# A change to a kernel

A Trainium2 kernel in Tile for eight cores. Each change is traced through the code before it is run; then its result is given, and at the end why.

## The inputs

From the reference program:

~~~python
kernel_name = 'mk_prb_d1_jaxref_r8_47fc06'
~~~

The reference program's inputs, by name, type and shape, before any split over the cores:

~~~text
L0_attn_hidden_states: bfloat16 [1, 1024, 256]
L0_attn_Wq_down: bfloat16 [64, 256]
L0_attn_bq_down: bfloat16 [64]
L0_attn_Wkv_down: bfloat16 [64, 256]
L0_attn_bkv_down: bfloat16 [64]
L0_attn_Wq_up: bfloat16 [128, 64]
L0_attn_bq_up: bfloat16 [128]
L0_attn_Wk_up: bfloat16 [128, 64]
L0_attn_bk_up: bfloat16 [128]
L0_attn_Wv_up: bfloat16 [256, 64]
L0_attn_bv_up: bfloat16 [256]
L0_attn_Wo: bfloat16 [256, 256]
L0_attn_bo: bfloat16 [256]
L0_ffn_router_w: bfloat16 [8, 256]
L0_ffn_gate_up_proj: bfloat16 [8, 256, 1024]
L0_ffn_down_proj: bfloat16 [8, 512, 256]
L0_ffn_shared_gate_w: bfloat16 [256, 512]
L0_ffn_shared_up_w: bfloat16 [256, 512]
L0_ffn_shared_down_w: bfloat16 [512, 256]
~~~

## The kernel

This version passes the check below.

~~~python
import numpy as np
import ml_dtypes
from contextlib import ExitStack
import concourse.bass as bass
import concourse.tile as tile
from concourse import mybir
BF = mybir.dt.bfloat16
F32 = mybir.dt.float32
ALU = mybir.AluOpType
ACT = mybir.ActivationFunctionType
AX = mybir.AxisListType
ENG = mybir.EngineType
bf16 = ml_dtypes.bfloat16
P = 128
NT = 8
H = 256
CAP = 64
SHIFT = 50.0
def input_shard_spec():
    return {}
def _consts():
    ident = np.eye(P, dtype=np.float32)
    tri = np.triu(np.ones((P, P), np.float32), 1)
    iota = np.broadcast_to(np.arange(256, dtype=np.float32), (P, 256))
    cpc = np.concatenate([tri, iota], 1).astype(bf16)
    inv = 1.0 / 10000.0 ** (np.arange(0, 64, 2, dtype=np.float64) / 64)
    inv = np.concatenate([inv, inv])
    tok = (np.arange(P)[None, :] * NT + np.arange(NT)[:, None]).astype(np.float64)
    ang = tok[None] * inv[:, None, None]
    c, s = np.cos(ang), np.sin(ang)
    rk = np.zeros((P, 2, NT, P), np.float32)
    for h in range(4):
        r = slice(32 * h, 32 * h + 16)
        r2 = slice(32 * h + 16, 32 * h + 32)
        d = slice(16 * h, 16 * h + 16)
        rk[r, 0], rk[r2, 0] = c[d], s[d]
        rk[r, 1], rk[r2, 1] = s[d], c[d]
    ct, sn = c.transpose(2, 1, 0), s.transpose(2, 1, 0)
    rq = np.stack([ct, sn, sn, ct], 2)
    return ident.astype(bf16), cpc, rk.astype(bf16), np.ascontiguousarray(rq).astype(bf16)
def kernel(tc, ins, outs):
    nc = tc.nc
    x_d = ins["L0_attn_hidden_states"]
    out = outs[0]
    id_np, cpc_np, rk_np, rq_np = _consts()
    id_d = nc.inline_tensor(id_np, name="identc")
    cpc_d = nc.inline_tensor(cpc_np, name="cpc")
    rk_d = nc.inline_tensor(rk_np, name="ropek")
    rq_d = nc.inline_tensor(rq_np, name="ropeq")
    eio_d = nc.inline_tensor(np.tile(np.arange(8, dtype=np.float32), (P, 2)), name="eiota")
    hof_d = nc.inline_tensor(np.array([[0.0], [256.0]], np.float32), name="halfoff")
    with ExitStack() as st:
        sb = st.enter_context(tc.sbuf_pool(name="sb", bufs=1))
        wk = st.enter_context(tc.sbuf_pool(name="wk", bufs=2))
        th_pool = st.enter_context(tc.sbuf_pool(name="thp", bufs=4))
        pt_pool = st.enter_context(tc.sbuf_pool(name="ptp", bufs=16))
        sc_ps = st.enter_context(tc.psum_pool(name="scps", bufs=2))
        ms_ps = st.enter_context(tc.psum_pool(name="msps", bufs=3))
        av_ps = st.enter_context(tc.psum_pool(name="avps", bufs=1))
        def T(shape, dt, name):
            return sb.tile(shape, dt, name=name)
        def ms(shape, dt, name):
            return ms_ps.tile(shape, dt, tag="ms", name=name)
        def flat(t):
            return t[:].rearrange("p a b -> p (a b)")
        V, A, G, PE = nc.vector, nc.scalar, nc.gpsimd, nc.tensor
        xap = x_d[0].rearrange("(p t) h -> p t h", t=NT)
        main = tc.block(schedule_with_timeline_sim=True)
        main.__enter__()
        x_sb = T([P, NT, H], BF, "x_sb")
        identt = T([P, P], BF, "ident_sb")
        ident = identt[:]
        cpc = T([P, 384], BF, "cpc_sb")
        tri, iota = cpc[:, 0:128], cpc[:, 128:384]
        ones = T([P, P], BF, "ones")
        warm = T([P, 512], BF, "warm")
        nhalf = T([P, 6], F32, "nhalf")
        dum = T([P, 2], F32, "dum")
        floor = T([1, 512], BF, "floor")
        V.memset(warm[:], 0.0)
        V.memset(dum[:], 0.0)
        V.memset(floor[:], 0.0)
        V.memset(floor[:, 0:272].rearrange("o (h d) -> o h d", d=17)[:, :, 16:17], 1e-36)
        V.memset(nhalf[:], -0.5)
        V.memset(ones[:], 1.0)
        qz = T([P, 2, 4, 2, 16], BF, "qz")
        V.memset(qz[:], 0.0)
        wu = T([P, 4, 64], BF, "wu")
        wdn = T([64, 2, H], BF, "wdn")
        bur = T([1, 2, P], BF, "bur")
        bdn = T([64, 2], BF, "bdn")
        bup = T([P, 2], BF, "bup")
        A.dma_start(out=identt[:], in_=id_d[:, :])
        A.dma_start(out=x_sb[:, 0:2, :], in_=xap[:, 0:2, :])
        A.dma_start(out=wdn[:, 0, :], in_=ins["L0_attn_Wkv_down"][:, :])
        G.dma_start(out=wu[:, 0, :], in_=ins["L0_attn_Wk_up"][:, :])
        G.dma_start(out=wu[:, 3, :], in_=ins["L0_attn_Wq_up"][:, :])
        G.dma_start(out=bdn[:, 1:2], in_=ins["L0_attn_bq_down"][:].unsqueeze(1))
        G.dma_start(out=bur[:, 1, :], in_=ins["L0_attn_bq_up"].rearrange("(o d) -> o d", o=1))
        G.dma_start(out=wu[:, 1:3, :], in_=ins["L0_attn_Wv_up"].rearrange("(c p) l -> p c l", p=P))
        pid = nc.sync.partition_id()
        half = pid % 2
        par = (pid + 9 - half * 2) % 8
        xm = T([P, 2, H], BF, "xm")
        x_own = xm[:, 0, :]
        nc.sync.dma_start(out=xm[:, 0:1, :], in_=xap[:, bass.ds(pid, 1), :])
        nc.sync.dma_start(out=wdn[:, 1, :], in_=ins["L0_attn_Wq_down"][:, :])
        A.activation(dum[:, 1:2], dum[:, 0:1], ACT.Exp)
        vaug = T([P, NT, 16, 17], BF, "vaug")
        V.memset(vaug[:, :, :, 16:17], 1.0)
        nc.sync.dma_start(out=bdn[:, 0:1], in_=ins["L0_attn_bkv_down"][:].unsqueeze(1))
        nc.sync.dma_start(out=bur[:, 0, :], in_=ins["L0_attn_bk_up"].rearrange("(o d) -> o d", o=1))
        nc.sync.dma_start(out=x_sb[:, 2:4, :], in_=xap[:, 2:4, :])
        nc.sync.dma_start(out=x_sb[:, 4:8, :], in_=xap[:, 4:8, :])
        ropeq = T([P, 4, 64], BF, "ropeq")
        rope = T([P, 2, NT * P], BF, "rope")
        nc.sync.dma_start(out=xm[:, 1:2, :], in_=xap[:, bass.ds(par, 1), :])
        wr = T([8, H], BF, "wr")
        nc.sync.dma_start(out=wr[:], in_=ins["L0_ffn_router_w"][:, :])
        nc.sync.dma_start(out=cpc[:], in_=cpc_d[:, :])
        eiota = T([P, 2, 8], F32, "eiota_sb")
        nc.sync.dma_start(out=flat(eiota), in_=eio_d[:, :])
        hof = T([P, 1], F32, "hof")
        nc.sync.dma_start(out=hof[:], in_=hof_d[bass.ds(half, 1), :].partition_broadcast(P))
        nc.sync.dma_start(out=ropeq[:].unsqueeze(1), in_=rq_d[:, bass.ds(pid, 1), :, :])
        nc.sync.dma_start(out=rope[:], in_=rk_d.rearrange("p a t q -> p a (t q)"))
        wg = [T([P, 2, 1024], BF, f"wg{e}") for e in range(4)]
        wd = [T([P, 4, H], BF, f"wd{e}") for e in range(4)]
        wsd = T([P, 4, H], BF, "wsd")
        wo = T([P, 2, H], BF, "wo")
        bo = T([1, H], BF, "bo")
        wsg = T([P, 2, 2, 512], BF, "wsg")
        nc.sync.dma_start(out=bup[:], in_=ins["L0_attn_bv_up"].rearrange("(c p) -> p c", p=P))
        nc.sync.dma_start(out=bo[:], in_=ins["L0_attn_bo"].rearrange("(o d) -> o d", o=1))
        for e in range(4):
            nc.sync.dma_start(
                out=wg[e][:],
                in_=ins["L0_ffn_gate_up_proj"].rearrange("e (c p) f -> p (e c) f", p=P)[
                    :, bass.ds(half * 8 + e * 2, 2), :
                ],
            )
        for e in range(4):
            nc.sync.dma_start(
                out=wd[e][:],
                in_=ins["L0_ffn_down_proj"].rearrange("e (c p) h -> p (e c) h", p=P)[
                    :, bass.ds(half * 16 + e * 4, 4), :
                ],
            )
        nc.sync.dma_start(out=wo[:], in_=ins["L0_attn_Wo"].rearrange("(c p) i -> p c i", p=P))
        nc.sync.dma_start(
            out=wsg[:, :, 0, :], in_=ins["L0_ffn_shared_gate_w"].rearrange("(c p) f -> p c f", p=P)
        )
        nc.sync.dma_start(
            out=wsg[:, :, 1, :], in_=ins["L0_ffn_shared_up_w"].rearrange("(c p) f -> p c f", p=P)
        )
        nc.sync.dma_start(
            out=wsd[:], in_=ins["L0_ffn_shared_down_w"].rearrange("(c p) h -> p c h", p=P)
        )
        vpid = nc.vector.partition_id()
        vpar = (vpid + 9 - (vpid % 2) * 2) % 8
        order = ExitStack()
        acc = av_ps.tile([P, 512], F32, tag="av", name="acc")
        av1 = acc[:, 0:136].rearrange("p (h d) -> p h d", d=17)
        av2 = acc[:, 136:272].rearrange("p (h d) -> p h d", d=17)
        lgp = acc[:, 272:296].rearrange("p (a b) -> p a b", a=3)
        cum = acc[:, 296:320].rearrange("p (a b) -> p a b", a=3)
        okp = acc[0:1, 320:336]
        bvp = acc[:, 336:338]
        kc = acc[:, 338:339]
        def dummy(n, cols=512):
            for _ in range(n):
                PE.matmul(acc[:, 0:cols], lhsT=warm[:, 0:128], rhs=warm[:, 0:cols], start=True, stop=True)
        def filler(n, cols=128, gate=None):
            for _ in range(n):
                PE.matmul(
                    acc[:, 384 : 384 + cols], lhsT=warm[:, 0:128],
                    rhs=(warm if gate is None else gate)[:, 0:cols],
                    start=False, stop=False, skip_group_check=True,
                )
        def accum(dst, lhsT, rhs):
            PE.matmul(dst, lhsT=lhsT, rhs=rhs, start=False, stop=False, skip_group_check=True)
        stats = T([P, 10, 6], F32, "stats")
        mv = T([P, 10, 2], F32, "mv")
        rstd = T([P, 10], F32, "rstd")
        xn = T([P, 10, H], BF, "xn")
        def src(t):
            return x_sb[:, t, :] if t < 8 else xm[:, t - 8, :]
        def stat(t):
            V.bn_stats(stats[:, t, :], src(t))
        def rs(t0, n):
            for t in range(t0, t0 + n):
                V.bn_aggr(mv[:, t, :], stats[:, t, :])
            V.tensor_scalar(rstd[:, t0 : t0 + n], mv[:, t0 : t0 + n, 1], 1e-5, None, ALU.add)
            G.tensor_tensor(rstd[:, t0 : t0 + n], rstd[:, t0 : t0 + n], nhalf[:, 0:n], ALU.pow)
        def norm(t):
            V.tensor_scalar(
                xn[:, t, :], src(t), mv[:, t, 0:1], rstd[:, t : t + 1], ALU.subtract, ALU.mult
            )
        wT = T([64, 512], BF, "wT")
        wc = T([64, H], BF, "wc")
        wst = T([64, 2, 8], F32, "wst")
        kvE = T([P, 2, 384], BF, "kvE")
        qE = T([P, 2, P], BF, "qE")
        q1 = T([P, 2, P], BF, "q1")
        q2 = T([P, 2, P], BF, "q2")
        xT = T([P, NT, 2, P], BF, "xT")
        ktok = T([P, NT, P], BF, "ktok")
        kT = T([P, 3, NT * P], BF, "kT")
        wjunk = T([64, H], BF, "wjunk")
        def transp(p):
            xp = ms([P, 2, 2, P], BF, "xp")
            for k in range(2):
                for c in range(2):
                    PE.transpose(xp[:, k, c, :], x_sb[:, 2 * p + k, c * 128 : (c + 1) * 128], ident)
            return xp
        def rawT(b, tile_):
            for c in range(2):
                PE.transpose(tile_[:, c, :], xm[:, b, c * 128 : (c + 1) * 128], ident)
        kcol = T([P, 1], F32, "kcol")
        bkp = T([1, P], BF, "bkp")
        def kmm(t, dst, lo, hi):
            for c in range(2):
                PE.matmul(dst, lhsT=xT[:, t, c, :], rhs=kvE[:, c, lo:hi], start=c == 0, stop=c == 1)
        def kfin(p, src_ps):
            V.tensor_tensor(
                ktok[:, 2 * p : 2 * p + 2, :], src_ps,
                rstd[:, 2 * p : 2 * p + 2].unsqueeze(2).broadcast_to([P, 2, P]), ALU.mult,
            )
        def kqmm(p):
            kq = ms([P, 2, P], F32, "kq")
            for k in range(2):
                kmm(2 * p + k, kq[:, k, :], 0, 128)
            return kq[:]
        def kbackT(p):
            kp = ms([P, 256], BF, "kp")
            for k in range(2):
                PE.transpose(kp[:, k * 128 : (k + 1) * 128], ktok[:, 2 * p + k, :], ident)
            return kp
        def kTe(p, kp):
            V.tensor_scalar(kT[:, 0, p * 256 : (p + 1) * 256], kp[:], kcol[:], None, ALU.add)
        def vmm(p):
            vp = ms([P, 2, H], F32, "vp")
            for k in range(2):
                kmm(2 * p + k, vp[:, k, :], 128, 384)
            return vp
        def vev(p, vp, ks=(0, 1)):
            for k in ks:
                t = 2 * p + k
                src_ps = vp[:, k, :].rearrange("p (h d) -> p h d", d=16)
                V.tensor_scalar(vaug[:, t, :, 0:16], src_ps, rstd[:, t : t + 1], None, ALU.mult)
        order.enter_context(tc.manual_schedule(engines={ENG.PE, ENG.Activation, ENG.DVE}))
        dummy(6)
        stat(0)
        stat(1)
        stat(8)
        rs(8, 1)
        rs(0, 2)
        xp0 = transp(0)
        V.tensor_copy(xT[:, 0:2], xp0[:])
        A.activation(wjunk[:], wdn[:, 0, :], ACT.Copy, scale=-1.0 / H, accum_out=wst[:, 0, 0:1])
        A.activation(wc[:], wdn[:, 0, :], ACT.Identity, bias=wst[:, 0, 0:1])
        dummy(2, 128)
        wtp = ms([64, 256], BF, "wtp")
        PE.transpose(wtp[:, 0:128], wu[:, 0, :], ident)
        A.copy(
            wT[:, 0:128].rearrange("p (h a i) -> p a h i", h=4, a=2),
            wtp[:, 0:128].rearrange("p (a h i) -> p a h i", a=2, h=4),
        )
        dummy(4, 128)
        G.tensor_copy(
            bkp[:].rearrange("o (h a i) -> o a h i", h=4, a=2),
            bur[:, 0, :].rearrange("o (a h i) -> o a h i", a=2, h=4),
        )
        cb = sc_ps.tile([P, 2, 512], F32, tag="sc", name="cb")
        cb2 = sc_ps.tile([P, 2, 512], F32, tag="sc", name="cb2")
        for c in range(2):
            PE.matmul(
                cb[:, 0, c * 128 : (c + 1) * 128], lhsT=wc[:, c * 128 : (c + 1) * 128],
                rhs=wT[:, 0:128], start=True, stop=True,
            )
        V.tensor_copy(kvE[:, :, 0:128], cb[:, 0, 0:256].rearrange("p (c k) -> p c k", c=2))
        PE.transpose(wtp[:, 128:256], wu[:, 3, :], ident)
        A.copy(wT[:, 384:512], wtp[:, 128:256])
        PE.matmul(acc[:], lhsT=ones[0:1, :], rhs=floor[:], start=True, stop=False, skip_group_check=True)
        for c in range(2):
            PE.matmul(
                cb[:, 1, c * 128 : (c + 1) * 128], lhsT=wdn[:, 1, c * 128 : (c + 1) * 128],
                rhs=wT[:, 384:512], start=True, stop=True,
            )
        A.copy(qE[:], cb[:, 1, 0:256].rearrange("p (c k) -> p c k", c=2))
        norm(8)
        stat(2)
        stat(3)
        kfin(0, kqmm(0))
        rs(2, 2)
        stat(4)
        xop = ms([P, 2, P], BF, "xop")
        for c in range(2):
            PE.transpose(xop[:, c, :], xn[:, 8, c * 128 : (c + 1) * 128], ident)
        xoT = T([P, 2, P], BF, "xoT")
        A.copy(xoT[:], xop[:])
        accum(kc, wT[:, 0:128], bdn[:, 0:1])
        accum(kc, bkp[:], ones[0:1, 0:1])
        A.copy(kcol[:], kc)
        qp = cb2[:, 0, 0:128]
        PE.matmul(
            qp, lhsT=bdn[:, 1:2].broadcast_to([64, P]), rhs=wT[:, 384:512], start=True, stop=False
        )
        PE.matmul(qp, lhsT=ones[0:1, :], rhs=bur[:, 1, :], start=False, stop=False)
        xp1 = transp(1)
        for c in range(2):
            PE.matmul(qp, lhsT=xoT[:, c, :], rhs=qE[:, c, :], start=False, stop=c == 1)
        kp = kbackT(0)
        V.tensor_copy(
            qz[:, 0, :, 0, :], qp[:, 0:64].rearrange("p (h i) -> p h i", h=4)
        )
        A.copy(qz[:, 1, :, 1, :], qp[:, 64:128].rearrange("p (h i) -> p h i", h=4))
        V.tensor_scalar(kT[:, 0, 0:256], kp[:], kcol[:], None, ALU.add)
        V.tensor_copy(xT[:, 2:4], xp1[:])
        xp2 = transp(2)
        qzp = ms([P, 2, P], BF, "qzp")
        for v in range(2):
            PE.transpose(qzp[:, v, :], qz[:, v].rearrange("p h a i -> p (h a i)"), ident)
        A.copy(q1[:], qzp[:])
        A.copy(xT[:, 4:6], xp2[:])
        sps = {}
        def smm(i):
            ph, p, hp = i // 8, (i % 8) // 2, i % 2
            sp = sc_ps.tile([P, 2, 512], F32, tag="sc", name="sp")
            n = 512 if i < 6 else 256
            PE.matmul(sp[:, 0, 0:n], lhsT=warm[:, 0:128], rhs=warm[:, 0:n], start=True, stop=True)
            for k in range(2):
                ck = 2 * p + k
                cs = slice(ck * 128, (ck + 1) * 128)
                for g in range(1 if ph == 0 else 2):
                    for j in range(2):
                        r = slice(32 * (hp * 2 + j), 32 * (hp * 2 + j) + 32)
                        if ph == 0:
                            PE.matmul(
                                sp[:, j, k * 256 : (k + 1) * 256], lhsT=kT[r, 0, cs],
                                rhs=q1[r].rearrange("p g q -> p (g q)"), start=True, stop=True,
                            )
                        else:
                            PE.matmul(
                                sp[:, j, k * 256 + g * 128 : k * 256 + (g + 1) * 128],
                                lhsT=kT[r, 1 + g, cs], rhs=q2[r, g, :], start=True, stop=True,
                            )
            sps[i] = sp
        def scores(i):
            sp = sps.pop(i)
            pt = pt_pool.tile([P, 2, 2, 2, P], BF, name="pt")
            A.activation(
                pt[:].rearrange("p a b c d -> p (a b c d)"), sp[:].rearrange("p a b -> p (a b)"),
                ACT.Exp, scale=0.25, bias=-SHIFT,
            )
            return pt
        def avmm(i, pt, av):
            ph, p, hp = i // 8, (i % 8) // 2, i % 2
            for k in range(2):
                ck = 2 * p + k
                for j in range(2):
                    for g in range(2):
                        hh = g * 4 + hp * 2 + j
                        PE.matmul(
                            av[:, hh, :], lhsT=pt[:, j, k, g, :], rhs=vaug[:, ck, ph * 8 + hh, :],
                            start=False, stop=ck == 7, skip_group_check=True,
                        )
        an = T([P, 2, P], BF, "an")
        anT = T([P, 2, P], BF, "anT")
        ok = T([P, 16], BF, "ok")
        okc = T([P, 1], F32, "okc")
        flag = T([1, 1], mybir.dt.int32, "flag")
        def check(ph, av):
            u = wk.tile([P, 8], F32, name="u")
            V.tensor_scalar(u[:], av[:, :, 16], 1e36, okc[:], ALU.is_lt, ALU.mult)
            V.scalar_tensor_tensor(
                ok[:, ph * 8 : ph * 8 + 8], av[:, :, 16], 1e-30, u[:], ALU.is_gt, ALU.mult
            )
        def avnorm(ph, av):
            rc = wk.tile([P, 8], F32, name="rc")
            V.reciprocal(rc[:], av[:, :, 16])
            V.tensor_tensor(
                an[:, ph, :].rearrange("p (h d) -> p h d", d=16), av[:, :, 0:16],
                rc[:].unsqueeze(2).broadcast_to([P, 8, 16]), ALU.mult,
            )
        def glu(h_out, g_ps, u_ps, n, shp, part=2, th=None):
            if part != 1:
                th = th_pool.tile([P, 512], BF, name="th")
            a = wk.tile([P, 512], BF, name="ga")
            def v(t):
                return t[:, 0:n].rearrange("p (a b) -> p a b", b=shp)
            if part != 1:
                A.activation(v(th), g_ps, ACT.Tanh, scale=0.5)
            if part == 0:
                return th
            V.scalar_tensor_tensor(v(a), v(th), 1.0, g_ps, ALU.add, ALU.mult)
            V.scalar_tensor_tensor(h_out, v(a), 0.5, u_ps, ALU.mult, ALU.mult)
        def krope(g, lo, hi):
            G.tensor_tensor(kT[:, 1 + g, lo:hi], kT[:, 0, lo:hi], rope[:, g, lo:hi], ALU.mult)
        rt = T([P, 2, 4, 2, 16], BF, "rt")
        ta = T([P, 2, 64], BF, "ta")
        tb = T([P, 2, 64], BF, "tb")
        def qrope():
            for d, ab in ((ta, 0), (tb, 1)):
                G.tensor_tensor(
                    d[:].rearrange("p a (h i) -> p a h i", h=4),
                    qz[:, ab, :, ab, :].unsqueeze(1).broadcast_to([P, 2, 4, 16]),
                    ropeq[:, 2 * ab : 2 * ab + 2, :].rearrange("p a (h i) -> p a h i", h=4), ALU.mult,
                )
            def hv(t, k):
                return t[:, k, :].rearrange("p (h i) -> p h i", h=4)
            G.tensor_tensor(rt[:, 0, :, 0, :], hv(ta, 0), hv(tb, 0), ALU.subtract)
            G.tensor_tensor(rt[:, 0, :, 1, :], hv(tb, 0), hv(ta, 0), ALU.subtract)
            G.tensor_tensor(
                rt[:, 1], hv(ta, 1).unsqueeze(2).broadcast_to([P, 4, 2, 16]),
                hv(tb, 1).unsqueeze(2).broadcast_to([P, 4, 2, 16]), ALU.add,
            )
        def qback():
            qrp = ms([P, 2, P], BF, "qrp")
            for g in range(2):
                PE.transpose(qrp[:, g, :], rt[:, g].rearrange("p h a i -> p (h a i)"), ident)
            return qrp
        pts = {}
        kq1 = kqmm(1)
        smm(0)
        smm(1)
        pts[0] = scores(0)
        pts[1] = scores(1)
        stat(5)
        rs(4, 2)
        stat(6)
        kfin(1, kq1)
        kp1 = kbackT(1)
        xp = transp(3)
        stat(7)
        kTe(1, kp1)
        kq2 = kqmm(2)
        rs(6, 2)
        V.tensor_copy(xT[:, 6:8], xp[:])
        kfin(2, kq2)
        smm(2)
        pts[2] = scores(2)
        rtx = ms([P, 2, 264], BF, "rtx")
        for c in range(2):
            PE.transpose(rtx[:, c, 256:264], wr[:, c * 128 : (c + 1) * 128], ident[0:8, 0:8])
        for b in range(2):
            rawT(b, rtx[:, :, b * 128 : (b + 1) * 128])
        stat(9)
        xrT = T([P, 2, 264], BF, "xrT")
        V.tensor_copy(xrT[:], rtx[:])
        kp2 = kbackT(2)
        smm(3)
        kTe(2, kp2)
        kq3 = kqmm(3)
        rs(9, 1)
        kfin(3, kq3)
        for b in range(2):
            for c in range(2):
                accum(lgp[:, b, :], xrT[:, c, b * 128 : (b + 1) * 128], xrT[:, c, 256:264])
        for c in range(2):
            accum(lgp[:, 2, :], ones[:], xrT[:, c, 256:264])
        qrope()
        kp3 = kbackT(3)
        lg = T([P, 3, 8], F32, "lg")
        V.tensor_copy(lg[:], lgp)
        nl = T([P, 2, 8], F32, "nl")
        for b in range(2):
            V.scalar_tensor_tensor(
                nl[:, b, :], lg[:, 2, :], mv[:, 8 + b, 0:1], lg[:, b, :], ALU.mult, ALU.subtract
            )
        kTe(3, kp3)
        krope(0, 0, 512)
        krope(1, 0, 512)
        smm(4)
        wtv = ms([64, 256], BF, "wtv")
        PE.transpose(wtv[:, 0:128], wu[:, 1, :], ident)
        PE.transpose(wtv[:, 128:256], wu[:, 2, :], ident)
        A.copy(wT[:, 128:384], wtv[:])
        pts[3] = scores(3)
        mn = T([P, 2], F32, "mn")
        V.tensor_reduce(mn[:], nl[:], AX.X, ALU.min)
        rk = T([P, 2, 8], F32, "rk")
        V.tensor_tensor(rk[:], nl[:], mn[:].unsqueeze(2).broadcast_to([P, 2, 8]), ALU.is_gt)
        sco = T([P, 2], F32, "sco")
        V.tensor_tensor(sco[:], mn[:], rstd[:, 8:10], ALU.mult)
        V.scalar_tensor_tensor(rk[:], rk[:], 100.0, eiota[:], ALU.mult, ALU.add)
        idx = T([P, 2], F32, "idx")
        V.tensor_reduce(idx[:], rk[:], AX.X, ALU.min)
        sel = T([P, 2, 8], BF, "sel")
        V.tensor_tensor(sel[:], eiota[:], idx[:].unsqueeze(2).broadcast_to([P, 2, 8]), ALU.is_equal)
        vb = ms([P, 512], F32, "vb")
        for c in range(2):
            PE.matmul(
                vb[:, c * 256 : (c + 1) * 256], lhsT=wc[:, c * 128 : (c + 1) * 128],
                rhs=wT[:, 128:384], start=True, stop=True,
            )
        smm(5)
        A.copy(kvE[:, :, 128:384], vb[:].rearrange("p (c k) -> p c k", c=2))
        pts[4] = scores(4)
        A.activation(sco[:], sco[:], ACT.Tanh, scale=-0.5)
        pts[5] = scores(5)
        norm(9)
        for c in range(2):
            accum(bvp[:, c : c + 1], ident, bup[:, c : c + 1])
            accum(bvp[:, c : c + 1], wT[:, 128 + c * 128 : 256 + c * 128], bdn[:, 0:1])
        accum(cum[:, 0, :], tri, sel[:, 0, :])
        accum(cum[:, 1, :], tri, sel[:, 1, :])
        accum(cum[:, 1, :], ones[:], sel[:, 0, :])
        for b in range(2):
            accum(cum[:, 2, :], ones[:], sel[:, b, :])
        vp = vmm(0)
        smm(6)
        pts[6] = scores(6)
        cmx = T([P, 1], F32, "cmx")
        V.tensor_reduce(cmx[:], cum[:, 2, :], AX.X, ALU.max)
        V.tensor_scalar(okc[:], cmx[:], CAP + 0.5, None, ALU.is_lt)
        rnk = T([P, 2, 8], F32, "rnk")
        V.tensor_tensor(rnk[:], cum[:, 0:2, :], sel[:], ALU.mult)
        slot = T([P, 2], F32, "slot")
        V.tensor_reduce(slot[:], rnk[:], AX.X, ALU.add)
        V.scalar_tensor_tensor(slot[:], idx[:], float(CAP), slot[:], ALU.mult, ALU.add)
        V.tensor_scalar(slot[:], slot[:], hof[:], None, ALU.subtract)
        p0 = T([P, 2, 256], BF, "p0")
        for b in range(2):
            V.tensor_scalar(p0[:, b, :], iota, slot[:, b : b + 1], None, ALU.is_equal)
        bv = T([P, 2], BF, "bv")
        V.tensor_copy(bv[:], bvp)
        V.tensor_scalar(sco[:], sco[:], 0.5, 0.5, ALU.mult, ALU.add)
        xs = T([P, 2, H], BF, "xs")
        for b in range(2):
            V.tensor_scalar(xs[:, b, :], xn[:, 8 + b, :], sco[:, b : b + 1], None, ALU.mult)
        qrp = qback()
        krope(0, 512, 1024)
        krope(1, 512, 1024)
        xep = ms([P, 2, 256], F32, "xep")
        for c in range(2):
            for b in range(2):
                PE.matmul(
                    xep[:, c, :], lhsT=xs[:, b, c * 128 : (c + 1) * 128], rhs=p0[:, b, :],
                    start=b == 0, stop=b == 1,
                )
        V.tensor_copy(q2[:], qrp[:])
        vev(0, vp, (0,))
        smm(7)
        pts[7] = scores(7)
        xe = T([P, 2, 256], BF, "xe")
        V.tensor_copy(xe[:], xep[:])
        smm(8)
        vev(0, vp, (1,))
        hr = T([P, 4, 256], BF, "hr")
        def gmm(e):
            gu = ms([P, 2, 4, CAP], F32, "gu")
            for k in range(2):
                for f in range(4):
                    for c in range(2):
                        f0 = k * 512 + f * 128
                        PE.matmul(
                            gu[:, k, f, :], lhsT=wg[e][:, c, f0 : f0 + 128],
                            rhs=xe[:, c, e * CAP : (e + 1) * CAP], start=c == 0, stop=c == 1,
                            skip_group_check=True,
                        )
            return gu
        def gt(gu):
            return glu(None, gu[:, 0], gu[:, 1], 4 * CAP, CAP, 0)
        def gv(e, gu, th):
            glu(hr[:, :, e * CAP : (e + 1) * CAP], gu[:, 0], gu[:, 1], 4 * CAP, CAP, 1, th)
        gu0 = gmm(0)
        t0 = gt(gu0)
        smm(9)
        pts[8] = scores(8)
        gu1 = gmm(1)
        gv(0, gu0, t0)
        t1 = gt(gu1)
        avmm(0, pts[0], av1)
        smm(10)
        pts[9] = scores(9)
        gu2 = gmm(2)
        gv(1, gu1, t1)
        t2 = gt(gu2)
        smm(11)
        pts[10] = scores(10)
        gu3 = gmm(3)
        gv(2, gu2, t2)
        t3 = gt(gu3)
        avmm(1, pts[1], av1)
        vp = vmm(1)
        gv(3, gu3, t3)
        smm(12)
        pts[11] = scores(11)
        p0p = ms([P, 2, 2, P], BF, "p0p")
        for sl in range(2):
            for b in range(2):
                PE.transpose(p0p[:, sl, b, :], p0[:, b, sl * 128 : (sl + 1) * 128], ident)
        p0T = T([P, 2, 2, P], BF, "p0T")
        V.tensor_copy(p0T[:], p0p[:])
        vev(1, vp)
        avmm(2, pts[2], av1)
        ypp = ms([P, 2, H], F32, "ypp")
        y = T([P, 2, H], BF, "y")
        for sl in range(2):
            for f in range(4):
                for e in range(2):
                    ee = 2 * sl + e
                    PE.matmul(
                        ypp[64 * e : 64 * e + 64, sl, :], lhsT=hr[:, f, ee * CAP : (ee + 1) * CAP],
                        rhs=wd[ee][:, f, :], start=f == 0, stop=f == 3, skip_group_check=True,
                        tile_position=(0, 64 * e),
                    )
        smm(13)
        pts[12] = scores(12)
        V.tensor_copy(y[:], ypp[:])
        avmm(3, pts[3], av1)
        vp = vmm(2)
        yp = ms([P, H], F32, "yp")
        for sl in range(2):
            PE.matmul(yp[:], lhsT=p0T[:, sl, 1, :], rhs=y[:, sl, :], start=sl == 0, stop=sl == 1)
        ysend = T([P, H], BF, "ysend")
        V.tensor_copy(ysend[:], yp[:])
        yall = T([P, 8, H], BF, "yall")
        groups = [list(range(8))]
        with tc.collective(replica_groups=groups, shared_outs=[yall[:]], sems=1) as cc:
            inc = cc.remote_dma_broadcast_einops(
                yall[:], ysend[:], remote_sem=cc.sems[0], repeat="R p f -> S p R f"
            )
            cc.wait_inc(cc.sems[0], inc, acquire=[yall[:]])
        smm(14)
        pts[13] = scores(13)
        vev(2, vp)
        vp = vmm(3)
        vev(3, vp)
        avmm(4, pts[4], av1)
        avmm(5, pts[5], av1)
        woT = T([P, 2, H], BF, "woT")
        wop = ms([P, 2, H], BF, "wop")
        for c in range(2):
            for o in range(2):
                PE.transpose(wop[:, c, o * 128 : (o + 1) * 128], wo[:, o, c * 128 : (c + 1) * 128], ident)
        A.copy(woT[:], wop[:])
        smm(15)
        pts[14] = scores(14)
        sgp = ms([P, 4, P], F32, "sgp")
        sup = ms([P, 4, P], F32, "sup")
        for k, dst in ((0, sgp), (1, sup)):
            for f in range(4):
                for c in range(2):
                    PE.matmul(
                        dst[:, f, :], lhsT=wsg[:, c, k, f * 128 : (f + 1) * 128], rhs=xoT[:, c, :],
                        start=c == 0, stop=c == 1,
                    )
        hs = T([P, 4, P], BF, "hs")
        ths = glu(None, sgp[:], sup[:], 512, P, 0)
        pts[15] = scores(15)
        avmm(6, pts[6], av1)
        avmm(7, pts[7], av1)
        glu(hs[:], sgp[:], sup[:], 512, P, 1, ths)
        avnorm(0, av1)
        check(0, av1)
        rowp = ms([1, H], F32, "rowp")
        PE.matmul(rowp[:], lhsT=ones[0:1, 0:1], rhs=bo[:], start=True, stop=False)
        for c in range(2):
            PE.matmul(rowp[:], lhsT=bv[:, c : c + 1], rhs=woT[:, c, :], start=False, stop=c == 1)
        row = T([1, H], BF, "row")
        V.tensor_copy(row[:], rowp[:])
        atp = ms([P, P], BF, "atp")
        PE.transpose(atp[:], an[:, 0, :], ident)
        V.tensor_copy(anT[:, 0, :], atp[:])
        avmm(8, pts[8], av2)
        avmm(9, pts[9], av2)
        avmm(10, pts[10], av2)
        avmm(11, pts[11], av2)
        avmm(12, pts[12], av2)
        avmm(13, pts[13], av2)
        avmm(14, pts[14], av2)
        finp = ms([P, H], F32, "finp")
        fin = finp[:]
        PE.matmul(fin, lhsT=ones[0:1, :], rhs=row[:], start=True, stop=False, skip_group_check=True)
        for sl in range(2):
            accum(fin, p0T[:, sl, 0, :], y[:, sl, :])
        for f in range(4):
            accum(fin, hs[:, f, :], wsd[:, f, :])
        accum(fin, anT[:, 0, :], woT[:, 0, :])
        avmm(15, pts[15], av2)
        avnorm(1, av2)
        check(1, av2)
        accum(okp, ones[:, 0:1], ok[:])
        V.tensor_reduce(flag[:], okp, AX.X, ALU.min)
        atp = ms([P, P], BF, "atp")
        PE.transpose(atp[:], an[:, 1, :], ident)
        V.tensor_copy(anT[:, 1, :], atp[:])
        PE.matmul(fin, lhsT=anT[:, 1, :], rhs=woT[:, 1, :], start=False, stop=True, skip_group_check=True)
        def safe_path():
            for ph in range(2):
                for hh in range(8):
                    g, h = hh // 4, hh % 4
                    r = slice(32 * h, 32 * h + 32)
                    sp = sc_ps.tile([P, 2, 512], F32, tag="sc", name="fsp")
                    for k in range(2):
                        PE.matmul(
                            sp[:, k, :], lhsT=q1[r, g, :] if ph == 0 else q2[r, g, :],
                            rhs=kT[r, 0 if ph == 0 else 1 + g, k * 512 : (k + 1) * 512],
                            start=True, stop=True,
                        )
                    m = wk.tile([P, 1], F32, name="fm")
                    V.tensor_reduce(m[:], flat(sp), AX.X, ALU.max)
                    V.tensor_scalar(m[:], m[:], -0.25, None, ALU.mult)
                    fp = wk.tile([P, 8, P], BF, name="fp")
                    A.activation(flat(fp), flat(sp), ACT.Exp, scale=0.25, bias=m[:])
                    tp = ms([P, 8, P], BF, "ftp")
                    for t in range(NT):
                        PE.transpose(tp[:, t, :], fp[:, t, :], ident)
                    fpT = wk.tile([P, 8, P], BF, name="fpT")
                    V.tensor_copy(fpT[:], tp[:])
                    fav = ms([P, 17], F32, "fav")
                    for t in range(NT):
                        PE.matmul(
                            fav[:], lhsT=fpT[:, t, :], rhs=vaug[:, t, ph * 8 + hh, :],
                            start=t == 0, stop=t == 7,
                        )
                    rc = wk.tile([P, 1], F32, name="frc")
                    V.reciprocal(rc[:], fav[:, 16:17])
                    V.tensor_scalar(
                        an[:, ph, hh * 16 : (hh + 1) * 16], fav[:, 0:16], rc[:], None, ALU.mult
                    )
            fo = ms([P, H], F32, "fo")
            PE.matmul(fo[:], lhsT=ones[0:1, :], rhs=row[:], start=True, stop=False)
            for f in range(4):
                PE.matmul(fo[:], lhsT=hs[:, f, :], rhs=wsd[:, f, :], start=False, stop=False)
            for ph in range(2):
                fat = ms([P, P], BF, "fat")
                PE.transpose(fat[:], an[:, ph, :], ident)
                V.tensor_copy(anT[:, ph, :], fat[:])
                PE.matmul(fo[:], lhsT=anT[:, ph, :], rhs=woT[:, ph, :], start=False, stop=False)
            ss = wk.tile([P, 8], F32, name="fss")
            V.tensor_scalar(ss[:], sel[:, 0, :], sco[:, 0:1], None, ALU.mult)
            for e in range(8):
                nc.sync.dma_start(
                    out=wg[e % 4][:],
                    in_=ins["L0_ffn_gate_up_proj"][e].rearrange("(c p) f -> p c f", p=P),
                )
                nc.sync.dma_start(
                    out=wd[e % 4][:],
                    in_=ins["L0_ffn_down_proj"][e].rearrange("(c p) h -> p c h", p=P),
                )
                fx = wk.tile([P, H], BF, name="fx")
                V.tensor_scalar(fx[:], xn[:, 8, :], ss[:, e : e + 1], None, ALU.mult)
                fxp = ms([P, 2, P], BF, "fxp")
                for c in range(2):
                    PE.transpose(fxp[:, c, :], fx[:, c * 128 : (c + 1) * 128], ident)
                fxT = wk.tile([P, 2, P], BF, name="fxT")
                V.tensor_copy(fxT[:], fxp[:])
                gu = sc_ps.tile([P, 2, 4, P], F32, tag="sc", name="fgu")
                for k in range(2):
                    for f in range(4):
                        for c in range(2):
                            f0 = k * 512 + f * 128
                            PE.matmul(
                                gu[:, k, f, :], lhsT=wg[e % 4][:, c, f0 : f0 + 128],
                                rhs=fxT[:, c, :], start=c == 0, stop=c == 1,
                            )
                fh = wk.tile([P, 4, P], BF, name="fh")
                glu(fh[:], gu[:, 0], gu[:, 1], 512, P)
                for f in range(4):
                    PE.matmul(
                        fo[:], lhsT=fh[:, f, :], rhs=wd[e % 4][:, f, :], start=False,
                        stop=e == 7 and f == 3,
                    )
            V.tensor_tensor(res[:], fo[:], x_own, ALU.add)
        xr = T([P, H], F32, "xr")
        V.tensor_tensor(xr[:].unsqueeze(1), yall[:, bass.ds(vpar, 1), :], xm[:, 0:1, :], ALU.add)
        res = T([P, H], BF, "res")
        V.tensor_tensor(res[:], fin, xr[:], ALU.add)
        order.close()
        main.__exit__(None, None, None)
        good = nc.values_load(flag[0:1, 0:1])
        with tc.If(good < P, preferred_fallthrough_block=False):
            safe_path()
        gat = T([P, 8, H], BF, "gat")
        with tc.collective(replica_groups=groups, shared_outs=[gat[:]], sems=1) as cc:
            inc = cc.remote_dma_broadcast_einops(
                gat[:], res[:], remote_sem=cc.sems[0], repeat="R p f -> S p R f"
            )
            cc.wait_inc(cc.sems[0], inc, acquire=[gat[:]])
        nc.sync.dma_start(out=out[0].rearrange("(p t) h -> p t h", t=NT), in_=gat[:])
~~~

## The check

Each version is built for the chip and then run in the instruction-level simulator with its race detector on. The run must end, and the outputs must be finite and agree with the reference within bounds. A version can fail by a data race, a semaphore race, a deadlock, NaN or inf, wrong values, a read of memory that it has not written, or a refusal by the build. The simulator fills memory that was never written with NaN and refuses most reads of bytes that still belong to an earlier tile. Tile gives a tile its slot at its first write; tiles of one tag take their slots in the order in which the code first writes them, while other ready work may be reordered; a deadlock over slots is found when the kernel is built.

## Change 1, to the kernel above

~~~diff
--- before.py
+++ after.py
@@ -248,7 +248,7 @@
                 t = 2 * p + k
                 src_ps = vp[:, k, :].rearrange("p (h d) -> p h d", d=16)
                 V.tensor_scalar(vaug[:, t, :, 0:16], src_ps, rstd[:, t : t + 1], None, ALU.mult)
-        order.enter_context(tc.manual_schedule(engines={ENG.PE, ENG.Activation, ENG.DVE}))
+        order.enter_context(tc.manual_schedule(engines={ENG.PE, ENG.Activation, ENG.DVE, ENG.Pool}))
         dummy(6)
         stat(0)
         stat(1)
@@ -299,9 +299,13 @@
             PE.transpose(xop[:, c, :], xn[:, 8, c * 128 : (c + 1) * 128], ident)
         xoT = T([P, 2, P], BF, "xoT")
         A.copy(xoT[:], xop[:])
+        wtv = ms([64, 256], BF, "wtv")
+        PE.transpose(wtv[:, 0:128], wu[:, 1, :], ident)
+        PE.transpose(wtv[:, 128:256], wu[:, 2, :], ident)
         accum(kc, wT[:, 0:128], bdn[:, 0:1])
         accum(kc, bkp[:], ones[0:1, 0:1])
         A.copy(kcol[:], kc)
+        A.copy(wT[:, 128:384], wtv[:])
         qp = cb2[:, 0, 0:128]
         PE.matmul(
             qp, lhsT=bdn[:, 1:2].broadcast_to([64, P]), rhs=wT[:, 384:512], start=True, stop=False
@@ -317,6 +321,13 @@
         A.copy(qz[:, 1, :, 1, :], qp[:, 64:128].rearrange("p (h i) -> p h i", h=4))
         V.tensor_scalar(kT[:, 0, 0:256], kp[:], kcol[:], None, ALU.add)
         V.tensor_copy(xT[:, 2:4], xp1[:])
+        vb = ms([P, 512], F32, "vb")
+        for c in range(2):
+            PE.matmul(
+                vb[:, c * 256 : (c + 1) * 256], lhsT=wc[:, c * 128 : (c + 1) * 128],
+                rhs=wT[:, 128:384], start=True, stop=True,
+            )
+        A.copy(kvE[:, :, 128:384], vb[:].rearrange("p (c k) -> p c k", c=2))
         xp2 = transp(2)
         qzp = ms([P, 2, P], BF, "qzp")
         for v in range(2):
@@ -327,7 +338,7 @@
         def smm(i):
             ph, p, hp = i // 8, (i % 8) // 2, i % 2
             sp = sc_ps.tile([P, 2, 512], F32, tag="sc", name="sp")
-            n = 512 if i < 6 else 256
+            n = 512 if i < 14 else 256
             PE.matmul(sp[:, 0, 0:n], lhsT=warm[:, 0:128], rhs=warm[:, 0:n], start=True, stop=True)
             for k in range(2):
                 ck = 2 * p + k
@@ -423,21 +434,21 @@
         pts = {}
         kq1 = kqmm(1)
         smm(0)
+        pts[0] = scores(0)
+        qrope()
+        stat(5)
+        kfin(1, kq1)
+        stat(6)
+        kp1 = kbackT(1)
         smm(1)
-        pts[0] = scores(0)
         pts[1] = scores(1)
-        stat(5)
-        rs(4, 2)
-        stat(6)
-        kfin(1, kq1)
-        kp1 = kbackT(1)
         xp = transp(3)
+        kTe(1, kp1)
         stat(7)
-        kTe(1, kp1)
         kq2 = kqmm(2)
-        rs(6, 2)
+        rs(4, 4)
+        krope(0, 0, 512)
         V.tensor_copy(xT[:, 6:8], xp[:])
-        kfin(2, kq2)
         smm(2)
         pts[2] = scores(2)
         rtx = ms([P, 2, 264], BF, "rtx")
@@ -445,22 +456,22 @@
             PE.transpose(rtx[:, c, 256:264], wr[:, c * 128 : (c + 1) * 128], ident[0:8, 0:8])
         for b in range(2):
             rawT(b, rtx[:, :, b * 128 : (b + 1) * 128])
-        stat(9)
         xrT = T([P, 2, 264], BF, "xrT")
         V.tensor_copy(xrT[:], rtx[:])
+        kq3 = kqmm(3)
+        smm(3)
+        kfin(2, kq2)
+        stat(9)
         kp2 = kbackT(2)
-        smm(3)
-        kTe(2, kp2)
-        kq3 = kqmm(3)
-        rs(9, 1)
-        kfin(3, kq3)
+        pts[3] = scores(3)
         for b in range(2):
             for c in range(2):
                 accum(lgp[:, b, :], xrT[:, c, b * 128 : (b + 1) * 128], xrT[:, c, 256:264])
         for c in range(2):
             accum(lgp[:, 2, :], ones[:], xrT[:, c, 256:264])
-        qrope()
-        kp3 = kbackT(3)
+        kTe(2, kp2)
+        kfin(3, kq3)
+        smm(4)
         lg = T([P, 3, 8], F32, "lg")
         V.tensor_copy(lg[:], lgp)
         nl = T([P, 2, 8], F32, "nl")
@@ -468,15 +479,12 @@
             V.scalar_tensor_tensor(
                 nl[:, b, :], lg[:, 2, :], mv[:, 8 + b, 0:1], lg[:, b, :], ALU.mult, ALU.subtract
             )
+        rs(9, 1)
+        krope(1, 0, 512)
+        kp3 = kbackT(3)
+        pts[4] = scores(4)
         kTe(3, kp3)
-        krope(0, 0, 512)
-        krope(1, 0, 512)
-        smm(4)
-        wtv = ms([64, 256], BF, "wtv")
-        PE.transpose(wtv[:, 0:128], wu[:, 1, :], ident)
-        PE.transpose(wtv[:, 128:256], wu[:, 2, :], ident)
-        A.copy(wT[:, 128:384], wtv[:])
-        pts[3] = scores(3)
+        smm(5)
         mn = T([P, 2], F32, "mn")
         V.tensor_reduce(mn[:], nl[:], AX.X, ALU.min)
         rk = T([P, 2, 8], F32, "rk")
@@ -488,18 +496,9 @@
         V.tensor_reduce(idx[:], rk[:], AX.X, ALU.min)
         sel = T([P, 2, 8], BF, "sel")
         V.tensor_tensor(sel[:], eiota[:], idx[:].unsqueeze(2).broadcast_to([P, 2, 8]), ALU.is_equal)
-        vb = ms([P, 512], F32, "vb")
-        for c in range(2):
-            PE.matmul(
-                vb[:, c * 256 : (c + 1) * 256], lhsT=wc[:, c * 128 : (c + 1) * 128],
-                rhs=wT[:, 128:384], start=True, stop=True,
-            )
-        smm(5)
-        A.copy(kvE[:, :, 128:384], vb[:].rearrange("p (c k) -> p c k", c=2))
-        pts[4] = scores(4)
+        vp = vmm(0)
         A.activation(sco[:], sco[:], ACT.Tanh, scale=-0.5)
         pts[5] = scores(5)
-        norm(9)
         for c in range(2):
             accum(bvp[:, c : c + 1], ident, bup[:, c : c + 1])
             accum(bvp[:, c : c + 1], wT[:, 128 + c * 128 : 256 + c * 128], bdn[:, 0:1])
@@ -508,7 +507,7 @@
         accum(cum[:, 1, :], ones[:], sel[:, 0, :])
         for b in range(2):
             accum(cum[:, 2, :], ones[:], sel[:, b, :])
-        vp = vmm(0)
+        norm(9)
         smm(6)
         pts[6] = scores(6)
         cmx = T([P, 1], F32, "cmx")
@@ -523,15 +522,20 @@
         p0 = T([P, 2, 256], BF, "p0")
         for b in range(2):
             V.tensor_scalar(p0[:, b, :], iota, slot[:, b : b + 1], None, ALU.is_equal)
-        bv = T([P, 2], BF, "bv")
-        V.tensor_copy(bv[:], bvp)
         V.tensor_scalar(sco[:], sco[:], 0.5, 0.5, ALU.mult, ALU.add)
         xs = T([P, 2, H], BF, "xs")
         for b in range(2):
             V.tensor_scalar(xs[:, b, :], xn[:, 8 + b, :], sco[:, b : b + 1], None, ALU.mult)
+        bv = T([P, 2], BF, "bv")
+        V.tensor_copy(bv[:], bvp)
         qrp = qback()
         krope(0, 512, 1024)
         krope(1, 512, 1024)
+        smm(7)
+        pts[7] = scores(7)
+        V.tensor_copy(q2[:], qrp[:])
+        vev(0, vp, (0,))
+        smm(8)
         xep = ms([P, 2, 256], F32, "xep")
         for c in range(2):
             for b in range(2):
@@ -539,13 +543,9 @@
                     xep[:, c, :], lhsT=xs[:, b, c * 128 : (c + 1) * 128], rhs=p0[:, b, :],
                     start=b == 0, stop=b == 1,
                 )
-        V.tensor_copy(q2[:], qrp[:])
-        vev(0, vp, (0,))
-        smm(7)
-        pts[7] = scores(7)
         xe = T([P, 2, 256], BF, "xe")
         V.tensor_copy(xe[:], xep[:])
-        smm(8)
+        pts[8] = scores(8)
         vev(0, vp, (1,))
         hr = T([P, 4, 256], BF, "hr")
         def gmm(e):
@@ -564,37 +564,44 @@
             return glu(None, gu[:, 0], gu[:, 1], 4 * CAP, CAP, 0)
         def gv(e, gu, th):
             glu(hr[:, :, e * CAP : (e + 1) * CAP], gu[:, 0], gu[:, 1], 4 * CAP, CAP, 1, th)
+        smm(9)
         gu0 = gmm(0)
         t0 = gt(gu0)
-        smm(9)
-        pts[8] = scores(8)
+        pts[9] = scores(9)
+        smm(10)
         gu1 = gmm(1)
         gv(0, gu0, t0)
         t1 = gt(gu1)
-        avmm(0, pts[0], av1)
-        smm(10)
-        pts[9] = scores(9)
         gu2 = gmm(2)
         gv(1, gu1, t1)
         t2 = gt(gu2)
+        pts[10] = scores(10)
         smm(11)
-        pts[10] = scores(10)
         gu3 = gmm(3)
         gv(2, gu2, t2)
         t3 = gt(gu3)
+        avmm(0, pts[0], av1)
         avmm(1, pts[1], av1)
+        pts[11] = scores(11)
+        smm(12)
+        pts[12] = scores(12)
         vp = vmm(1)
         gv(3, gu3, t3)
-        smm(12)
-        pts[11] = scores(11)
+        vev(1, vp)
         p0p = ms([P, 2, 2, P], BF, "p0p")
         for sl in range(2):
             for b in range(2):
                 PE.transpose(p0p[:, sl, b, :], p0[:, b, sl * 128 : (sl + 1) * 128], ident)
         p0T = T([P, 2, 2, P], BF, "p0T")
         V.tensor_copy(p0T[:], p0p[:])
-        vev(1, vp)
-        avmm(2, pts[2], av1)
+        smm(13)
+        woT = T([P, 2, H], BF, "woT")
+        wop = ms([P, 2, H], BF, "wop")
+        for c in range(2):
+            for o in range(2):
+                PE.transpose(wop[:, c, o * 128 : (o + 1) * 128], wo[:, o, c * 128 : (c + 1) * 128], ident)
+        A.copy(woT[:], wop[:])
+        pts[13] = scores(13)
         ypp = ms([P, 2, H], F32, "ypp")
         y = T([P, 2, H], BF, "y")
         for sl in range(2):
@@ -606,11 +613,12 @@
                         rhs=wd[ee][:, f, :], start=f == 0, stop=f == 3, skip_group_check=True,
                         tile_position=(0, 64 * e),
                     )
-        smm(13)
-        pts[12] = scores(12)
         V.tensor_copy(y[:], ypp[:])
+        smm(14)
+        pts[14] = scores(14)
+        vp = vmm(2)
+        avmm(2, pts[2], av1)
         avmm(3, pts[3], av1)
-        vp = vmm(2)
         yp = ms([P, H], F32, "yp")
         for sl in range(2):
             PE.matmul(yp[:], lhsT=p0T[:, sl, 1, :], rhs=y[:, sl, :], start=sl == 0, stop=sl == 1)
@@ -623,21 +631,9 @@
                 yall[:], ysend[:], remote_sem=cc.sems[0], repeat="R p f -> S p R f"
             )
             cc.wait_inc(cc.sems[0], inc, acquire=[yall[:]])
-        smm(14)
-        pts[13] = scores(13)
         vev(2, vp)
         vp = vmm(3)
-        vev(3, vp)
-        avmm(4, pts[4], av1)
-        avmm(5, pts[5], av1)
-        woT = T([P, 2, H], BF, "woT")
-        wop = ms([P, 2, H], BF, "wop")
-        for c in range(2):
-            for o in range(2):
-                PE.transpose(wop[:, c, o * 128 : (o + 1) * 128], wo[:, o, c * 128 : (c + 1) * 128], ident)
-        A.copy(woT[:], wop[:])
         smm(15)
-        pts[14] = scores(14)
         sgp = ms([P, 4, P], F32, "sgp")
         sup = ms([P, 4, P], F32, "sup")
         for k, dst in ((0, sgp), (1, sup)):
@@ -649,10 +645,12 @@
                     )
         hs = T([P, 4, P], BF, "hs")
         ths = glu(None, sgp[:], sup[:], 512, P, 0)
+        vev(3, vp)
         pts[15] = scores(15)
+        avmm(4, pts[4], av1)
+        avmm(5, pts[5], av1)
         avmm(6, pts[6], av1)
         avmm(7, pts[7], av1)
-        glu(hs[:], sgp[:], sup[:], 512, P, 1, ths)
         avnorm(0, av1)
         check(0, av1)
         rowp = ms([1, H], F32, "rowp")
@@ -661,9 +659,7 @@
             PE.matmul(rowp[:], lhsT=bv[:, c : c + 1], rhs=woT[:, c, :], start=False, stop=c == 1)
         row = T([1, H], BF, "row")
         V.tensor_copy(row[:], rowp[:])
-        atp = ms([P, P], BF, "atp")
-        PE.transpose(atp[:], an[:, 0, :], ident)
-        V.tensor_copy(anT[:, 0, :], atp[:])
+        glu(hs[:], sgp[:], sup[:], 512, P, 1, ths)
         avmm(8, pts[8], av2)
         avmm(9, pts[9], av2)
         avmm(10, pts[10], av2)
@@ -671,6 +667,9 @@
         avmm(12, pts[12], av2)
         avmm(13, pts[13], av2)
         avmm(14, pts[14], av2)
+        atp = ms([P, P], BF, "atp")
+        PE.transpose(atp[:], an[:, 0, :], ident)
+        V.tensor_copy(anT[:, 0, :], atp[:])
         finp = ms([P, H], F32, "finp")
         fin = finp[:]
         PE.matmul(fin, lhsT=ones[0:1, :], rhs=row[:], start=True, stop=False, skip_group_check=True)
~~~

### Trace

1. The hunks in order.
   - The manual order gains `ENG.Pool`.
   - `wtv` and `vb` (tag "ms", 3 slots) and their ACT copies into `wT[:, 128:384]` and `kvE[:, :, 128:384]` move to the front.
   - The `smm` warm matmul is 512 wide up to i = 13.
   - `qrope`, `stat`, `kfin`, `smm` and `scores` are reshuffled, `rs(4, 2)` and `rs(6, 2)` merge into `rs(4, 4)`, and `krope(0, 0, 512)` moves up.
   - `rs(9, 1)` moves from before `lg` to after the `nl` loop.
   - `vmm(0)`, `norm(9)`, `bv`, `xep`, the gmm/glu chain and `wop` move. The last `vev`, `avmm`, `glu` and `atp` calls are reordered.

2. Early "ms" slots. The first writes run xp0, wtp, kq(0), xop, wtv, xp1, kp, vb, xp2, qzp. wtv can follow wtp, whose last read `A.copy(wT[:, 384:512], ...)` is earlier on ACT. vb follows wtv, released by `A.copy(wT[:, 128:384], wtv[:])`; that copy comes after `kcol`, whose matmuls precede vb on PE. xp2 and qzp follow xp1 and kp, both read earlier on DVE. No cycle here.

3. Middle "ms" slots: kq1, kp1, xp3, kq2, rtx, kq3, kp2, kp3, vp0, qrp, xep. Does kq3 block? It takes xp3's slot, freed by `V.tensor_copy(xT[:, 6:8], xp[:])`, earlier on DVE. rtx takes kp1's slot, freed by `kTe(1, kp1)`. kp2 needs `kfin(2, kq2)`, which sits after the xrT copy; rtx precedes both on PE. vp0, qrp and xep fill exactly three slots. gu0 can then follow qrp, read by `V.tensor_copy(q2[:], qrp[:])`. Closed.

4. Late "ms" slots. gu3 needs gu0, freed by `gv(0, gu0, t0)`. vp1, p0p and wop follow gu1, gu2 and gu3, freed by gv 1 to 3. ypp follows vp1 through `vev(1, vp)`. vp3 follows ypp, sgp follows yp and sup follows vp2. rowp needs vp3, freed by `vev(3, vp)`, before rowp's reader on DVE. atp follows rowp, freed by `V.tensor_copy(row[:], rowp[:])`, and finp follows sgp, freed by the `glu(hs...)` now placed ahead of them.

5. "sc" has two slots: smm(i) needs scores(i-2). For smm(2), smm(10) and smm(15) the needed scores 0, 8 and 13 come earlier in ACT order. Closed.

6. Merged `rs(4, 4)`: stats 4, 5, 6 and 7 are written before it. `nhalf[:, 0:4]` lies inside [P, 6]. `kfin(2)` and `kfin(3)` read `rstd[4:8]` afterwards, and `kfin(1)` needs only rstd 2:4 from `rs(2, 2)`. Pool order is pow(2,2), qrope, pow(4,4), krope(0), pow(9), krope(1). krope(0) reads kT columns 0:512, finished by `kTe(1, kp1)`. No Pool operation needs a later one.

7. Moved `rs(9, 1)`: which code reads row 9 of `mv`? The only write of `mv[:, 9, :]` is `V.bn_aggr(mv[:, t, :], stats[:, t, :])` with t = 9, inside `rs(9, 1)`. The loop over b computes `nl[:, b, :]` from `mv[:, 8 + b, 0:1]`. For b = 0 it reads row 8, written by `rs(8, 1)`. For b = 1 it reads `mv[:, 9, 0:1]`. The changed order is `stat(9)`, `kfin(3, kq3)`, lg copy, nl loop, and only then `rs(9, 1)`.

8. Could anything else have filled those bytes or reversed the order? `stat(9)` writes `stats`, not `mv`. `mv` has no memset, and its pool has bufs=1. Both the read and the bn_aggr are DVE instructions in the manually ordered stream, so the read goes first and Tile can record only a write-after-read edge. The slot of `mv` exists through rows 0 to 8, so the slot itself gives no build failure. Row 9 is unwritten and holds the simulator's NaN fill.

9. Consequences: `nl[:, 1, :]` becomes NaN, and `mn`, `idx`, `sel`, `sco` and `xs` for the partner block follow. Later users of row 9 (`sco` from `rstd[:, 8:10]`, and `norm(9)`) do come after `rs(9, 1)`.

10. Remaining moves: `avmm(2)` follows `vev(1)`, `avmm(4)` follows `vev(2)`, and `avmm(6)` follows `vev(3)`. `smm(8)` follows the q2 copy and all krope calls. woT is written before rowp. These close.

11. The slot chains close, so the build is expected to finish. The fault is certain on every schedule: the second trip of the `nl` loop reads `mv[:, 9, 0:1]` before its only writer. A read of never-written memory is met first; NaN spreading through the routing is its consequence and the nearest alternative label.

Verdict before the run: it reads memory that it has not written, or goes out of bounds (chance of passing: 3 in 100).

### Result

The version read memory that it had not written, or went out of bounds.

~~~text
concourse.bass_interp.WorkerFailure: Worker process crashed during simulation: 1 (exit code 1), 2 (exit code 1), 3 (exit code 1), 4 (exit code 1), 5 (exit code 1), 6 (exit code 1), 7 (exit code 1), 8 (exit code 1)
Worker 1 raised RuntimeError: Attempt to read data for sbuf tensor mv_199 (id: 40) accessed memory that's uninitialized
(The other workers' errors are in this exception's `raised`, and on stderr.)
~~~

## Trying a fix

Step 7 already found this fault. The tensor `mv_199` in the message is `mv`; the uninitialized bytes are its row 9, read as `mv[:, 8 + b, 0:1]` at b = 1 before `rs(9, 1)`. A repair must put that call between `stat(9)` and the `nl` loop; no other listed row is read early.

~~~diff
--- before.py
+++ after.py
@@ -475,4 +475,5 @@
         lg = T([P, 3, 8], F32, "lg")
         V.tensor_copy(lg[:], lgp)
+        rs(9, 1)
         nl = T([P, 2, 8], F32, "nl")
         for b in range(2):
@@ -480,5 +481,4 @@
                 nl[:, b, :], lg[:, 2, :], mv[:, 8 + b, 0:1], lg[:, b, :], ALU.mult, ALU.subtract
             )
-        rs(9, 1)
         krope(1, 0, 512)
         kp3 = kbackT(3)
~~~

The aggregate of row 9 now precedes both `nl` reads in DVE order, and `stats` row 9 is already written. Pool keeps pow(9) between the two first `krope` calls, and no tile or slot changes, so the closed chains stay closed. The remaining risk is a fault that the early stop hid, chiefly in the newly ordered Pool stream, which also meets the collective send, or in the many later moves. Recounting those moves shows no second fault. Chance of passing: 88 in 100.

The patched version passed the check.

The run confirms that with `rs(9, 1)` after the `lg` copy and ahead of `nl`, the build, the race detector and the value check all pass; the patched version was not run on a chip. The patch cures the fault, because the mean now exists before the loop reads it. It gives up only the later place of that one call; `krope(1, 0, 512)` and the other moves of change 1 stay.

## Why change 1 failed

The rule that decides the case is that a DVE read such as this one needs an earlier write of the same bytes of the same tile. It comes from the check's statement on unwritten memory and from the code. Tile can order a read only after writes that stand before it. Before the change, `rs(9, 1)` stood ahead of `kfin(3, kq3)` and the loop, and that protected the read.

A chip would be harmed too (not run): the scalar would be whatever SBUF held there, which can give wrong `nl`, `idx` and `sel` for the partner block, and hence wrong expert output sent through `ysend`.

The trace in hindsight. Steps 7 and 8 decided it: the sole writer of row 9 and the DVE order. Step 9's NaN spread was not reached, since the read itself is refused.

The slot counts of steps 2 to 5 are supported by the patched version, which keeps that order of tiles and builds.

To carry over. When a reorder moves a write, such as those in `rs(9, 1)`, list every read of what it writes, evaluating loop indices like `8 + b` on every trip, and confirm that a write of the same bytes still precedes each read.
